# A change to a kernel

A Trainium2 kernel in raw Bass. Each change is traced through the code before it is run; then its result is given, and at the end why.

## The inputs

From the reference program:

~~~python
kernel_name = 'mk_hybrid_d2_jaxref_r4_5d9b63'
~~~

The reference program's inputs, by name, type and shape:

~~~text
L0_attn_a_x: float32 [8, 512, 256]
L0_attn_a_W_q: float32 [256, 256]
L0_attn_a_W_k: float32 [256, 256]
L0_attn_a_W_v: float32 [256, 256]
L0_attn_a_W_o: float32 [256, 256]
L0_attn_a_W_down_kv: float32 [256, 64]
L0_attn_a_W_up_k: float32 [64, 256]
L0_attn_a_W_up_v: float32 [64, 256]
L0_attn_b_Wqkv: float32 [256, 768]
L0_attn_b_Wo: float32 [256, 256]
L0_ffn_Wg: float32 [256, 256]
L0_ffn_bg: float32 [256]
L0_ffn_We: float32 [8, 256, 256]
L0_ffn_be: float32 [8, 256]
L1_attn_a_qkv_w: float32 [768, 256]
L1_attn_a_out_w: float32 [256, 256]
L1_attn_a_out_b: float32 [256]
L1_attn_b_w_dk: float32 [256, 128]
L1_attn_b_b_dk: float32 [128]
L1_attn_b_w_dv: float32 [256, 128]
L1_attn_b_b_dv: float32 [128]
L1_attn_b_w_uk: float32 [128, 256]
L1_attn_b_b_uk: float32 [256]
L1_attn_b_w_uv: float32 [128, 256]
L1_attn_b_b_uv: float32 [256]
L1_attn_b_w_o: float32 [256, 256]
L1_attn_b_b_o: float32 [256]
L1_ffn_Wr: float32 [256, 8]
L1_ffn_W1: float32 [8, 256, 1024]
L1_ffn_W2: float32 [8, 1024, 256]
~~~

## The kernel

This version passes the check below. Parts that the changes do not touch are left out, as marked.

~~~python
from contextlib import ExitStack
import numpy as np
import concourse.bass as bass
from concourse import mybir
F32, BF16, F16 = mybir.dt.float32, mybir.dt.bfloat16, mybir.dt.float16
I32, U32 = mybir.dt.int32, mybir.dt.uint32
ALU, ACT, AX = mybir.AluOpType, mybir.ActivationFunctionType, mybir.AxisListType
P = 128
NB, S, D = 8, 512, 256
H, HD = 16, 16
E = 8
F = 1024
# ... lines 13 to 30 left out
RANK_TILES = 8
HALF_W = 2 * F
X_SCALE, W1_TOP, W2_TOP = 16.0, 4.0, 16384.0
XPLACES = 3
RANKED = [range(0, 1), range(1, 2), range(2, 4), range(4, 6), range(6, 8)]
def dispatch(pool, g, rows, xe, tiles, scattered, paced_by=None):
    for n, i in enumerate(tiles):
        if paced_by:
            pool.wait_ge(paced_by, n + 1)
        pool.indirect_dma_start(out=xe, out_offset=bass.IndirectOffsetOnAxis(ap=g["slot"][:, i:i + 1], axis=0),
                                in_=rows[:, i, :], in_offset=None, bounds_check=xe.shape[0] - 1,
                                oob_is_err=False).then_inc(scattered, 16)
def routed_small(nc, g, ins, results):
# ... lines 44 to 46 left out
    with ExitStack() as ctx:
# ... lines 48 to 56 left out
        we, be = sb("we", [P, 2, E * D], F32), sb("be", [P, E * D], F32)
# ... lines 58 to 78 left out
        slots_ready, te_ready = sem("slots_ready"), sem("tile_experts_ready")
        scattered = [sem(f"dispatched{h}") for h in range(2)]
# ... lines 81 to 93 left out
        def _(pool):
# ... lines 95 to 97 left out
            for h in range(2):
                pool.wait_ge(slots_ready, h + 1)
                dispatch(pool, g, XN, xe[h], range(HALF_TILES * h, HALF_TILES * h + HALF_TILES), scattered[h],
# ... lines 101 to 106 left out
        def _(sp):
            sp.dma_start(wg[:, :, :], ins["wg"]).then_inc(gate_loaded, 16)
            sp.dma_start(bg[:, :], ins["bg"]).then_inc(gate_loaded, 16)
            def load(n):
                half, rows = place(n)
                if n % EXPERT_TILES == 0:
                    sp.wait_ge(scattered[half], 16 * HALF_TILES)
# ... lines 114 to 129 left out
        def _(pe):
# ... lines 131 to 150 left out
            def count(h):
                pe.wait_ge(oh_ready, h + 1)
                flat = ohb[:, :, :].rearrange("p t e -> p (t e)")
                pe.matmul(psR[:, :, :].rearrange("p t e -> p (t e)"), g["before"][:, :], flat, start=True,
                          stop=True).then_inc(counted, 1)
                pe.matmul(psC[:, :, :].rearrange("p t e -> p (t e)"), g["ones"][:, :], flat, start=True,
                          stop=True).then_inc(counted, 1)
# ... lines 158 to 174 left out
            for q in range(1, NQ):
                turn_normal(q)
                score(q - 1)
                if q == NQ // 2 + 1:
                    count(0)
            score(NQ - 1)
            pe.wait_ge(l_taken, 2 * NQ)
            count(1)
# ... lines 183 to 193 left out
        def _(act):
# ... lines 195 to 205 left out
            def exps(q):
                for t in range(4):
                    i = 4 * q + t
                    act.wait_ge(top_done, i * 3 + 4 - t % 2)
                    if i >= 2:
                        act.wait_ge(exp_done, i - 1)
                    act.activation(ex[:, t % 2, :], lg[:, i // 2 % 4, t % 2, :], ACT.Exp, bias=ntop[:, i:i + 1],
                                   accum_out=sums[:, i:i + 1]).then_inc(exp_done, 1)
# ... lines 214 to 222 left out
            for q in range(NQ):
# ... lines 224 to 227 left out
                exps(q)
# ... lines 229 to 233 left out
        def _(dve):
# ... lines 235 to 262 left out
            def slots(h):
# ... lines 264 to 284 left out
                dve.tensor_copy(slot[:, ts], rank[:, :]).then_inc(slots_ready, 1)
# ... lines 286 to 315 left out
class Results:
# ... lines 317 to 323 left out
    def gather(self, pool, q, paced_by=None, start=0):
        g = self.g
        for n, i in enumerate(range(4 * q, 4 * q + 4)):
# ... lines 327 to 358 left out
def routed_large(nc, g, ins, last_layer):
    X, XN, slot, rows = g["X"], g["XN"], g["slot"], g["rows"]
    token = TOKEN_LAST if last_layer else TOKEN
    to = ins["out"] if last_layer else g["next_rows"]
    WIDTH = D if last_layer else D + 2
    MV, RSTD, con = g["MV"], g["RSTD"], g["con"]
    GT = RANK_TILES
    FC = F // P
    QT = CAP // P
    with ExitStack() as ctx:
# ... lines 369 to 376 left out
        TOPS, SPREAD = slice(2 * GT * E, 2 * GT * E + P), slice(2 * GT * E + P, 2 * GT * E + P + 2)
        wg, xnT = sb("wg", [P, 2, 32], F32), sb("xnT", [P, 2, 2, S], F32)
        lgT = sb("lgT", [P, 2, P], F32)
        lg, rk = sb("lg", [P, NT, E], F32), sb("rk", [P, GT, E], F32)
        over = sb("over", [P, GT, E], F32)
        ohb = sb("ohb", [P, GT, E], BF16)
        tots, incs = ({n: sb(f"{of}{n}", [P, E, n + 1], F32) for n in (4, GT)} for of in ("tot", "inc"))
        resets = {4: con["resets_carry4"], GT: con["resets_carry"]}
# ... lines 385 to 391 left out
            power, inverse, wscale = sb("power", [P, 2], F32), sb("inverse", [P, 2], F32), sb("wscale", [P, 2, 2], F32)
            ones2 = sb("ones2", [2, P], F32)
        xin, xT = sb("xin", [P, XPLACES, QT, ROW_W], F32), sb("xT", [P, 2, 2, 2, S], F16)
        xnn, gate = sb("xnn", [P, 2, QT, D], F32), sb("gate", [P, 2, QT], F32)
        hT = sb("hT", [P, 2, FC, S], F16)
        y, st = sb("y", [P, 2, QT, D + 2], F32), sb("st", [P, QT, 6], F32)
        scattered, slots_ready = sem("scattered"), sem("slots_ready")
        gate_loaded, root, rstd_done, xn_ready = sem("gate_loaded"), sem("root"), sem("rstd_done"), sem("xn_ready")
        n_ready, n_taken = sem("normal_turned"), sem("normal_taken")
        wg_cleared, s_ready, s_taken = sem("gate_cleared"), sem("scores_ready"), sem("scores_taken")
        l_ready, l_taken = sem("logits_ready"), sem("logits_taken")
        oh_ready, counted, steps = sem("one_hot_ready"), sem("counted"), sem("steps")
        shifted, exp_done, gated = sem("shifted"), sem("exp_done"), sem("gated")
        w_loaded = [sem(f"w_loaded{i}") for i in range(2)]
        x_loaded = [sem(f"x_loaded{i}") for i in range(XPLACES)]
        sent = [sem(f"sent{i}") for i in range(2)]
        kept, xnn_ready = sem("kept"), sem("tokens_normal")
        y_added, y_stats, y_done = sem("y_added"), sem("y_stats"), sem("y_done")
        t_ready, t_taken = sem("t_ready"), sem("t_taken")
        h_ready, y_ready = sem("h_ready"), sem("y_ready")
        x_high, h_high, h_taken = sem("x_high"), sem("h_high"), sem("h_taken")
        gates_scaled = sem("gates_scaled")
        w_tops, tops_turned, tops_masked, tops_spread = (sem(n) for n in ("w_tops", "tops_turned", "tops_masked",
                                                                          "tops_spread"))
        scales_ready, w_high, w_scaled = sem("scales_ready"), sem("w_high"), sem("w_scaled")
        w_first, w_split, ones2_set = sem("w_first"), sem("w_split"), sem("ones2_set")
        w_kept = [sem(f"w_kept{i}") for i in range(2)]
        block = ctx.enter_context(nc.Block())
        def tiles_of(n):
            return slice(4 * RANKED[n][0], 4 * RANKED[n][-1] + 4)
        def piece(of, k):
            return of[:, k // 2, k % 2 * HALF_W // 2:(k % 2 + 1) * HALF_W // 2]
        def low_part(eng, e, k, done):
            p = e % 2
            eng.wait_ge(w_high, 4 * e + k + 1)
            eng.wait_ge(w_scaled, 4 * e + k + 1)
            eng.tensor_tensor(piece(w16[:, p, 1], k), piece(w32[:, p], k), piece(w16[:, p, 0], k), ALU.subtract).then_inc(
                done, 1)
        @block.gpsimd
        def _(pool):
            if not last_layer:
                pool.memset(ones2[:, :], 1.0).then_inc(ones2_set, 1)
            pool.memset(wg[:, :, :], 0.0).then_inc(wg_cleared, 1)
            pool.wait_ge(g["cleared"], 16 * g["clears"])
            for n in range(len(RANKED)):
                pool.wait_ge(slots_ready, n + 1)
                dispatch(pool, g, rows, g["cap_xe"], range(NT)[tiles_of(n)], scattered)
            pool.wait_ge(kept, 16 * NB)
            for e in range(E):
                if not last_layer and e + 1 < E:
                    for k in range(4):
                        low_part(pool, e + 1, k, w_split)
                for t in range(QT):
                    pool.wait_ge(y_added if last_layer else y_done, e * QT + (t + 1))
                    pool.indirect_dma_start(
                        out=to, out_offset=bass.IndirectOffsetOnAxis(ap=xin[:, e % XPLACES, t, token:token + 1].bitcast(I32), axis=0),
                        in_=y[:, e % 2, t, 0:WIDTH], in_offset=None, bounds_check=T - 1, oob_is_err=False).then_inc(
                            sent[e % 2], 16)
        @block.sync
        def _(sp):
            def weights(e, p):
                if last_layer:
                    sp.dma_start(w16[:, p], g["w_parts"][e]).then_inc(w_loaded[p], 16)
                    return
                sp.dma_start(w32[:, p, 0, :].rearrange("p (c f) -> p c f", c=2), ins["w1"][e]).then_inc(w_loaded[p], 16)
                sp.dma_start(w32[:, p, 1, :].rearrange("p (f d) -> p f d", d=D), ins["w2"][e]).then_inc(w_loaded[p], 16)
            def keep_parts(e, p):
                if e == 0:
                    sp.wait_ge(w_first, 4)
                else:
                    sp.wait_ge(w_split, 4 * e)
                sp.dma_start(g["w_parts"][e], w16[:, p]).then_inc(w_kept[p], 16)
            def tokens(e):
                place, before = e % XPLACES, e - XPLACES
                if before >= 0:
                    sp.wait_ge(sent[before % 2], 16 * QT * (before // 2 + 1))
                sp.dma_start(xin[:, place, :, :], g["cap_xe"][e * CAP:(e + 1) * CAP, :].rearrange(
                    "(q p) d -> p q d", p=P)).then_inc(x_loaded[place], 16)
            sp.wait_ge(wg_cleared, 1)
            sp.dma_start(wg[:, :, 0:E], ins["wg"]).then_inc(gate_loaded, 16)
# ... lines 472 to 477 stand in the diff
            for e in range(XPLACES):
                tokens(e)
            if last_layer:
# ... lines 481 to 488 stand in the diff
                    if e + 2 < E:
                        weights(e + 2, e % 2)
                    if XPLACES <= e + 2 < E:
                        tokens(e + 2)
                for p in range(2):
                    sp.wait_ge(w_kept[p], 16 * (E // 2))
            sp.wait_ge(kept, 16 * NB)
            for p in range(2):
                sp.wait_ge(sent[p], 16 * QT * (E // 2))
        @block.tensor
        def _(pe):
            def turn_normal(q):
                pe.wait_ge(xn_ready, 4 * q + 4)
                for c in range(2):
                    if q:
                        pe.wait_ge(n_taken, 2 * q + (c - 1))
                    for t in range(4):
                        last = pe.transpose(psT[:, c, t * P:(t + 1) * P], XN[:, 4 * q + t, c * P:(c + 1) * P], g["ident"][:, :])
                    last.then_inc(n_ready, 1)
            def score(q):
                pe.wait_ge(n_taken, 2 * q + 2)
                if q >= 2:
                    pe.wait_ge(s_taken, q - 1)
                for c in range(2):
                    for t in range(4):
                        last = pe.matmul(psY[32 * t:32 * t + 32, q % 2, 0:P], wg[:, c, :], xnT[:, q % 2, c, t * P:(t + 1) * P],
                                         start=(c == 0), stop=(c == 1))
                last.then_inc(s_ready, 1)
            def turn_scores(q):
                pe.wait_ge(s_taken, q + 1)
                if q >= 2:
                    pe.wait_ge(l_taken, q - 1)
                pe.transpose(psY[:, q % 2, P:2 * P], lgT[:, q % 2, :], g["ident"][:, :]).then_inc(l_ready, 1)
            def count(n):
                width = 4 * len(RANKED[n]) * E
                pe.wait_ge(oh_ready, n + 1)
                flat = ohb[:, 0:width // E, :].rearrange("p t e -> p (t e)")
                pe.matmul(psS[:, 0:width], g["before"][:, :], flat, start=True, stop=True).then_inc(counted, 1)
                pe.matmul(psS[:, width:2 * width], g["ones"][:, :], flat, start=True, stop=True).then_inc(counted, 1)
            def turn_tops(e):
                pe.wait_ge(w_tops, 2 * e + 2)
                pe.transpose(psS[0:2, TOPS], wtop[:, e % 2, :], g["ident"][:, :]).then_inc(tops_turned, 1)
            def spread_tops(e):
                if e == 0:
                    pe.wait_ge(ones2_set, 1)
                pe.wait_ge(tops_masked, e + 1)
                pe.matmul(psS[:, SPREAD], ones2[:, :], diag[:, :], start=True, stop=True).then_inc(tops_spread, 1)
            turn_normal(0)
            pe.wait_ge(gate_loaded, 16)
            score(0)
            for q in range(NB):
# ... lines 540 to 550 stand in the diff
                for c in range(2):
                    if not (isinstance(n, int) and n == 0):
                        pe.wait_ge(t_taken, n * 2 + (c - 1))
                    for t in range(QT):
                        last = pe.transpose(psT[:, c, t * P:(t + 1) * P], xnn[:, p, t, c * P:(c + 1) * P], g["ident"][:, :])
                    last.then_inc(t_ready, 1)
            PRODUCTS = ((0, 0), (0, 1), (1, 0))
            def inner(j, p):
                n = j * 2 + p
                if last_layer:
                    pe.wait_ge(w_loaded[p], j * 16 + 16)
                elif n == 0:
                    pe.wait_ge(w_first, 4)
                else:
                    pe.wait_ge(w_split, 4 * n)
                pe.wait_ge(t_taken, n * 2 + 2)
                for f in range(FC):
                    if n * FC + f >= 3:
                        pe.wait_ge(h_taken, n * FC + f - 2)
                    for c in range(2):
                        for wp, xp in PRODUCTS:
                            last = pe.matmul(psH[:, (n * FC + f) % 3, :], w1s[p][wp][:, c, f * P:(f + 1) * P],
                                             xT[:, p, xp, c, :], start=(c + wp + xp == 0), stop=(c + wp == 2))
                    last.then_inc(h_ready, 1)
            def outer(j, p):
                n = j * 2 + p
                if n == 0:
                    pe.wait_ge(l_taken, NB)
                pe.wait_ge(h_taken, n * FC + FC)
                for t in range(QT):
                    if not (n == 0 and t < 2):
                        pe.wait_ge(y_added, n * QT + (t - 1))
                    for f in range(FC):
                        for hp, wp in PRODUCTS:
                            last = pe.matmul(psY[:, t % 2, 0:D], hT[:, hp, f, t * P:(t + 1) * P], w2s[p][wp][:, f, :],
                                             start=(f + hp + wp == 0), stop=(f + hp == FC))
                    last.then_inc(y_ready, 1)
                    if not last_layer and n + 2 < E and t >= 2:
                        (turn_tops if t == 2 else spread_tops)(n + 2)
            if not last_layer:
                for e in range(2):
                    turn_tops(e)
                    spread_tops(e)
            turn(0, 0)
            def pair(j, more):
                inner(j, 0)
                turn(j, 1)
                outer(j, 0)
                inner(j, 1)
                if more:
                    turn(j + 1, 0)
                outer(j, 1)
            pair(0, True)
            for j in range(1, E // 2 - 1):
                pair(j, True)
            pair(E // 2 - 1, False)
        @block.scalar
        def _(act):
            act.activation(RSTD[:, 1, :], MV[:, :, 1], ACT.Sqrt, bias=g["eps"][:, :]).then_inc(root, 1)
            def exps(n):
                some = over[:, 0:4 * len(RANKED[n]), :]
                act.wait_ge(shifted, n + 1)
                act.activation(some, some, ACT.Exp).then_inc(exp_done, 1)
            for q in range(NB):
                for c in range(2):
                    act.wait_ge(n_ready, 2 * q + (c + 1))
# ... lines 617 to 629 stand in the diff
                    act.activation(xT[:, n % 2, 0, c, :], psT[:, c, :], ACT.Copy, scale=X_SCALE).then_inc(x_high, 1)
            def high_part(e, k):
                p = e % 2
                if k == 0:
                    act.wait_ge(scales_ready, e + 1)
                    if e >= 2:
                        act.wait_ge(y_ready, (e - 1) * QT)
                        act.wait_ge(w_kept[p], 16 * (e // 2))
                act.activation(piece(w16[:, p, 0], k), piece(w32[:, p], k), ACT.Copy,
                               scale=wscale[:, p, k // 2:k // 2 + 1]).then_inc(w_high, 1)
            def scaled(e, k):
                p = e % 2
                act.activation(piece(w32[:, p], k), piece(w32[:, p], k), ACT.Copy,
                               scale=wscale[:, p, k // 2:k // 2 + 1]).then_inc(w_scaled, 1)
            if not last_layer:
                for k in range(4):
                    high_part(0, k)
                    scaled(0, k)
            take(0)
            for n in range(E):
                for f in range(FC):
                    act.wait_ge(h_ready, n * FC + (f + 1))
                    if n and f == 0:
                        act.wait_ge(y_ready, n * QT)
                    act.activation(hT[:, 0, f, :], psH[:, (n * FC + f) % 3, :], ACT.Relu).then_inc(h_high, 1)
                    if not last_layer and n + 1 < E:
                        (high_part if f % 2 == 0 else scaled)(n + 1, f // 2)
                if n + 1 < E:
                    take(n + 1)
        @block.vector
        def _(dve):
            done = [0]
            def link(ins_):
                done[0] += 1
                ins_.then_inc(steps, 1)
                dve.wait_ge(steps, done[0])
            def over_experts(ap, n):
                return ap.unsqueeze(2).to_broadcast([P, n, E])
            def over_tiles(ap, n):
                return ap.unsqueeze(1).to_broadcast([P, n, E])
            def normalise(q):
                for i in range(4 * q, 4 * q + 4):
                    dve.tensor_scalar(XN[:, i, :], X[:, i, :], MV[:, i, 0:1], RSTD[:, 0, i:i + 1], ALU.subtract,
                                      ALU.mult).then_inc(xn_ready, 1)
            def logits(q):
                dve.wait_ge(l_ready, q + 1)
                dve.tensor_copy(lg[:, 4 * q:4 * q + 4, :], psY[:, q % 2, P:2 * P].rearrange(
                    "p (t e) -> p t e", t=4)[:, :, 0:E]).then_inc(l_taken, 1)
            def one_hot(n):
                ts, m = tiles_of(n), 4 * len(RANKED[n])
                dve.wait_ge(l_taken, RANKED[n][-1] + 1)
                link(dve.tensor_reduce(top[:, ts], lg[:, ts, :], AX.X, ALU.max))
                dve.tensor_tensor(over[:, 0:m, :], lg[:, ts, :], over_experts(top[:, ts], m), ALU.subtract).then_inc(shifted, 1)
                link(dve.tensor_tensor(rk[:, 0:m, :], lg[:, ts, :], over_experts(top[:, ts], m), ALU.is_ge))
                link(dve.tensor_tensor(rk[:, 0:m, :], rk[:, 0:m, :], over_tiles(con["down8"], m), ALU.mult))
                link(dve.tensor_reduce(best[:, ts], rk[:, 0:m, :], AX.X, ALU.max))
                dve.tensor_tensor(ohb[:, 0:m, :], over_tiles(con["down8"], m), over_experts(best[:, ts], m),
                                  ALU.is_equal).then_inc(oh_ready, 1)
                link(dve.tensor_scalar(base[:, ts], best[:, ts], -float(CAP), float(CAP * E), ALU.mult, ALU.add))
                if n:
                    before = 4 * len(RANKED[n - 1])
                    link(dve.tensor_copy(tots[m][:, :, 0:1], incs[before][:, :, before:before + 1]))
            def slots(n):
                ts, m = tiles_of(n), 4 * len(RANKED[n])
                tot, inc = tots[m], incs[m]
                dve.wait_ge(exp_done, n + 1)
                link(dve.tensor_reduce(sums[:, ts], over[:, 0:m, :], AX.X, ALU.add))
                dve.reciprocal(rows[:, ts, GATE], sums[:, ts]).then_inc(gated, 1)
                dve.wait_ge(counted, 2 * n + 2)
                link(dve.tensor_copy(tot[:, :, 1:m + 1], psS[:, m * E:2 * m * E].rearrange("p (t e) -> p e t", e=E)))
                link(dve.tensor_tensor_scan(inc[:, :, :].rearrange("p e t -> p (e t)"), resets[m],
                                            tot[:, :, :].rearrange("p e t -> p (e t)"), 0.0, ALU.mult, ALU.add))
                link(dve.tensor_tensor(tot[:, :, :], inc[:, :, :], tot[:, :, :], ALU.subtract))
                link(dve.tensor_tensor(rk[:, 0:m, :], psS[:, 0:m * E].rearrange("p (t e) -> p t e", e=E),
                                       tot[:, :, 1:m + 1].rearrange("p e t -> p t e"), ALU.add))
                link(dve.tensor_tensor(rk[:, 0:m, :], rk[:, 0:m, :], ohb[:, 0:m, :], ALU.mult))
                link(dve.tensor_reduce(rank[:, ts], rk[:, 0:m, :], AX.X, ALU.add))
                link(dve.tensor_scalar(keep[:, ts], rank[:, ts], float(CAP), BIG, ALU.is_ge, ALU.mult))
                link(dve.tensor_tensor(rank[:, ts], rank[:, ts], base[:, ts], ALU.add))
                dve.wait_ge(gated, n + 1)
                dve.tensor_tensor(slot[:, ts], rank[:, ts], keep[:, ts], ALU.add).then_inc(slots_ready, 1)
# ... lines 711 to 715 left out
            link(dve.memset(tots[4 * len(RANKED[0])][:, :, 0:1], 0.0))
# ... lines 717 to 721 left out
            for n, batches in enumerate(RANKED):
                for q in batches:
                    logits(q)
                    if q == batches[-1]:
# ... lines 726 to 729 left out
            def normal_tokens(e):
                p, x = e % 2, e % XPLACES
                dve.wait_ge(x_loaded[x], e // XPLACES * 16 + 16)
# ... lines 733 to 774 left out
            def outputs(n):
                p = n % 2
                for t in range(QT):
# ... lines 778 to 782 left out
                    dve.scalar_tensor_tensor(y[:, p, t, 0:D], psY[:, t % 2, 0:D], gate[:, p, t:t + 1],
                                             xin[:, n % XPLACES, t, 0:D],
# ... lines 785 to 829 left out
         "before": sb("before", [P, P], BF16), "ones": sb("ones", [P, P], BF16),
# ... lines 831 to 877 left out
def prepare(nc, g, w, folded):
# ... lines 879 to 883 left out
    with ExitStack() as ctx:
        X, MV = g["X"], g["MV"]
        before = ctx.enter_context(nc.sbuf_tensor("before_f", [P, P], F32))
# ... lines 887 to 907 left out
        def _(sp):
            def load_tokens(batches):
                for q in batches:
                    sp.dma_start(X[:, 4 * q:4 * q + 4, :], w["x"][q]).then_inc(x_loaded[q], 16)
            for (grp, names), batches in zip(groups.items(), (range(2), range(2, 5), range(5, NB))):
                for n in names:
                    sp.dma_start(t[n][tuple(slice(None) for _ in SHAPES[n])], w[n]).then_inc(loaded[grp], 16)
                load_tokens(batches)
# ... lines 916 to 920 left out
            for i, n in enumerate(BANKS):
# ... lines 922 to 929 left out
        def _(pe):
            pe.wait_ge(loaded["a"], 16 * len(groups["a"]))
            for i, n in enumerate(("wkT", "wvT")):
# ... lines 933 to 955 left out
            for i, (up, b) in enumerate((("uk", "bdk"), ("uv", "bdv"))):
# ... lines 957 to 994 left out
            dve.tensor_copy(g["before"][:, :], before[:, :])
def mha_layer(nc, g, ins, decay, scale, project_q, biased, aside=(), results=None):
# ... lines 997 to 1069 left out
    with ExitStack() as ctx:
# ... lines 1071 to 1391 left out
        def _(act):
# ... lines 1393 to 1436 left out
            for i, (o, c, v) in enumerate(CHAINS):
# ... lines 1438 to 1700 left out
def single_head_layer(nc, g, ins, results):
# ... lines 1702 to 1704 left out
    with ExitStack() as ctx:
# ... lines 1706 to 1821 left out
        def _(act):
# ... lines 1823 to 1839 left out
            def exps(b, qt):
                n = b * 4 + qt
                W = (qt + 1) * P
                act.wait_ge(nm_done, n + 1)
                if not (isinstance(n, int) and n < 2):
                    act.wait_ge(p_ready, n - 1)
                if not (isinstance(n, int) and n < 4):
                    act.wait_ge(rec_done, n - 3)
                act.activation(pr[:, qt % 2, 0:W], sc[:, qt % 2, 0:W], ACT.Exp, bias=nm[:, qt:qt + 1], scale=scale,
                               accum_out=total[:, qt:qt + 1]).then_inc(exp_done, 1)
# ... lines 1850 to 1858 left out
            exps(0, 0)
            exps(0, 1)
            def body(b, p, last=False):
# ... lines 1862 to 1867 left out
                exps(b, 2)
                take_probs(b, 1)
                ahead(2)
                exps(b, 3)
# ... lines 1872 to 1876 left out
                if not last:
                    exps(b + 1, 0)
                    exps(b + 1, 1)
# ... lines 1880 to 2067 left out
~~~

## The check

Each version is built for the chip and then run in the instruction-level simulator with its race detector on. The run must end, and the outputs must be finite and agree with the reference within bounds. A version can fail by a data race, a semaphore race, a deadlock, NaN or inf, wrong values, a read of memory that it has not written, or a refusal by the build. The simulator fills memory that was never written with NaN and refuses most reads of bytes that still belong to an earlier tile.

## Change 1, to the kernel above

~~~diff
--- before.py
+++ after.py
@@ -472,6 +472,7 @@
             for p in range(2):
                 weights(p, p)
             for q in range(NB):
+                sp.wait_ge(scattered, 16 * GT * q)
                 keep_rows = to[4 * q * P:(4 * q + 4) * P, :].rearrange("(t p) d -> p t d", p=P)
                 sp.dma_start(keep_rows, rows[:, 4 * q:4 * q + 4, 0:WIDTH]).then_inc(kept, 16)
             sp.wait_ge(scattered, 16 * NT)
@@ -481,8 +482,8 @@
                 for e in range(2, E):
                     sp.wait_ge(y_ready, (e - 2) * QT + QT)
                     weights(e, e % 2)
-                    if e >= XPLACES:
-                        tokens(e)
+                    if e + 1 < E:
+                        tokens(e + 1)
             else:
                 for e in range(E):
                     keep_parts(e, e % 2)
@@ -540,11 +541,11 @@
                 if q + 1 < NB:
                     turn_normal(q + 1)
                 turn_scores(q)
+                for n, batches in enumerate(RANKED):
+                    if q == batches[-1]:
+                        count(n)
                 if q + 1 < NB:
                     score(q + 1)
-                for n, batches in enumerate(RANKED):
-                    if q == min(batches[-1] + (len(batches) > 1), NB - 1):
-                        count(n)
             def turn(j, p):
                 n = j * 2 + p
                 pe.wait_ge(xnn_ready, n * QT + QT)
@@ -617,13 +618,14 @@
                     if c == 0 and q >= 2:
                         act.wait_ge(s_ready, q - 1)
                     act.copy(xnT[:, q % 2, c, :], psT[:, c, :]).then_inc(n_taken, 1)
+                for n, batches in enumerate(RANKED):
+                    if q == batches[-1] + 1:
+                        exps(n)
                 act.wait_ge(s_ready, q + 1)
                 if q >= 2:
                     act.wait_ge(l_ready, q - 1)
                 act.copy(lgT[:, q % 2, :], psY[:, q % 2, 0:P]).then_inc(s_taken, 1)
-                for n, batches in enumerate(RANKED):
-                    if q == min(batches[-1] + 1, NB - 1):
-                        exps(n)
+            exps(len(RANKED) - 1)
             def take(n):
                 for c in range(2):
                     act.wait_ge(t_ready, n * 2 + (c + 1))
~~~

### Trace

1. The diff, in order.
 - SP keep loop: adds `sp.wait_ge(scattered, 16 * GT * q)` before each `keep_rows` store; semaphores `scattered`, `kept`.
 - SP last-layer loop: `tokens(e)` for e >= 3 becomes `tokens(e + 1)` while e + 1 < 8; `xin`, `x_loaded`, `sent`.
 - PE: `count(n)` moves before `score(q + 1)`, at q equal to `batches[-1]`; `psS`, `ohb`, `counted`.
 - ACT: `exps(n)` moves ahead of the `lgT` copy at `batches[-1] + 1`, and the last `exps` follows the loop; `over`, `exp_done`.

2. Can each new SP wait be met? `GT = RANK_TILES` = 8, so the thresholds for q = 0..7 are 0, 128, 256, 384, 512, 640, 768, 896. The increments come from `dispatch(pool, g, rows, g["cap_xe"], range(NT)[tiles_of(n)], scattered)`, 16 per tile. `RANKED` covers batches 0, 1, 2-3, 4-5, 6-7, giving 4 + 4 + 8 + 8 + 8 = 32 tiles. The total is 512, which agrees with eight batches of 512 tokens in tiles of 128 and with the later `sp.wait_ge(scattered, 16 * NT)`.

3. q = 0 passes at once, and q = 4 needs all 512. At q = 5 the wait asks for 640. Does another producer add to `scattered`? It is created locally by `sem("scattered")`; no other printed line of `routed_large` increments it, and Pool calls dispatch over `RANKED` once. The value stays at 512, so SP never passes q = 5.

4. What follows from that stop? `kept` has received five increments, 80. Pool then stands at `pool.wait_ge(kept, 16 * NB)`, which needs 128. SP also never reaches `tokens(0)`, so `x_loaded` cannot advance and DVE's `normal_tokens` waits on it. The loop stands outside the `if last_layer` branch, so the first large layer already stops.

5. Are the intermediate waits sound as well? At q = 1 the value 128 is meant to be tiles 0 to 7. Tile 8 is issued after `slots_ready` reaches 3, with no wait on tile 7's completion or on SP. DMA completion is not FIFO, and the Trainium skill's DMA page warns that DMAs in flight sharing one semaphore can fill each other's count. So a later tile's increments could meet 128 or 256, which is a possible semaphore race. The `keep_rows` store reads `rows` rather than the dispatch destination, so this wait supplies no data it needs. Whether this is reported before the stop depends on how increments are ordered by the detector.

6. Does the token move overwrite live data? At e = 2, `tokens(3)` targets place 0 and waits on `sent[0]` >= 16 * QT, the scatters of expert 0. At e = 4, `tokens(5)` waits on `sent[0]` for expert 2; at e = 6, `tokens(7)` waits for expert 4 on the same semaphore. Experts 3 to 7 are each loaded once. The wait inside `tokens` covers expert e - 2, whose outputs the enclosing `y_ready` wait already requires, so there is no circular need here.

7. Can the earlier count block PE? For n = 2, q = 3: `count(2)` needs `oh_ready` 3, so DVE needs logits 3, which come from `turn_scores(3)` just before it. `score(4)` is not required for those. For n = 4, q = 7 is the last trip, as before. `count` writes `psS`, while `score` writes `psY`. Its reuse of `psS` after the previous `slots` rests partly on DVE call order in omitted lines 726 to 729, so nothing is charged there.

8. Can the earlier exps block ACT? n = 0 runs at q = 1 after both `n_taken` increments of that trip. `shifted` 1 needs the scores of batch 0, and ACT copied `lgT` for batch 0 in the previous trip. PE's `turn_scores(0)` needs only that copy. n = 2 runs at q = 4 on batches 2 and 3, both already copied. n = 4 runs once after the loop; its batch-7 copy is ahead of it. No added cycle appears in the printed lines.

9. Two faults stand. The shared-count race at 128 is possible earlier, but tile 8 depends on later ranking work and the intended increments normally arrive first. The wait for 640 against a supply of 512 fails on every schedule and leaves SP, Pool and the expert stage stuck. The forecast is a hang at the q = 5 wait, with a semaphore-race report as the alternative.

Verdict before the run: it deadlocks (chance of passing: 2 in 100).

### Result

The version failed with a semaphore race.

~~~text
SemaphoreRace: Pool (I-27388) increments semaphore 109:experts3x_scattered from 128 to 144 and is not ordered after SP (I-27684)'s wait for it >= 128, which can be met by Pool (I-27362) (incremented it to 16), Pool (I-27365) (incremented it to 32), Pool (I-27368) (incremented it to 48), Pool (I-27371) (incremented it to 64), Pool (I-27375) (incremented it to 80), Pool (I-27378) (incremented it to 96), Pool (I-27381) (incremented it to 112), Pool (I-27384) (incremented it to 128) and also by Pool (I-27365) (incremented it to 32), Pool (I-27368) (incremented it to 48), Pool (I-27371) (incremented it to 64), Pool (I-27375) (incremented it to 80), Pool (I-27378) (incremented it to 96), Pool (I-27381) (incremented it to 112), Pool (I-27384) (incremented it to 128) and this update: on hardware the wait may pass after either.
~~~

## Trying a fix

Step 5 found the reported race: SP's wait for 128 on `scattered` stands beside Pool's update from 128 to 144. Step 3's 640 against 512 is the same line's second fault. A repair must supply a count that no later dispatch can help meet; only the total `16 * NT` does.

~~~diff
--- before.py
+++ after.py
@@ -472,9 +472,8 @@
             for p in range(2):
                 weights(p, p)
+            sp.wait_ge(scattered, 16 * NT)
             for q in range(NB):
-                sp.wait_ge(scattered, 16 * GT * q)
                 keep_rows = to[4 * q * P:(4 * q + 4) * P, :].rearrange("(t p) d -> p t d", p=P)
                 sp.dma_start(keep_rows, rows[:, 4 * q:4 * q + 4, 0:WIDTH]).then_inc(kept, 16)
-            sp.wait_ge(scattered, 16 * NT)
             for e in range(XPLACES):
                 tokens(e)
~~~

All 32 dispatches are needed for 512, and none follows, so the partial waits and the impossible 640 are both gone. The stores still follow the dispatches. Pool issues every dispatch before it waits on `kept`, so no printed cycle appears. The remaining risk is the earlier `tokens(e + 1)` wait on `sent`, which likely relies on a left-out DVE wait before `y` is rewritten, and the moved counts beside left-out DVE order. Chance of passing: 86 in 100.

The patched version passed the check.

The run confirms that waiting for the full count of 512 removes both the race and the hang; the patched version was not run on a chip. It adds more order than needed: no store may start until all 32 dispatches have landed, so the overlap of stores and dispatches is given up. "A repair must supply a count" on `scattered` is too strong: `slots_ready`, raised in order by the vector queue, could pace the stores instead. The forecast's DVE wait before `y` is rewritten is a guess at left-out lines.

## Why change 1 failed

The deciding rule is that an increment which a wait did not count must be ordered after the wait or after the increments that it counted. Pool's dispatch loop gives neither. The DMA page of the Trainium skill has the physical ground: up to 16 engines raise the semaphore for one DMA, and they finish independently. Before the change, SP waited on `scattered` for the total alone, which leaves no later increment to stand in.

The second fault has a plainer rule: a wait must not ask for more than its producers supply.

On a chip the wait could pass early, but the guarded store reads `rows`, which the dispatch only reads too, and the original kernel stored with no wait there. The race itself would therefore corrupt nothing. The hang at q = 5 (640 asked, 512 supplied) would still stop the chip; not run.

The trace in hindsight. Step 9 went wrong in its ranking. Step 5 had found the race, with the missing order between tile 8 and SP. Step 9 then set it behind the hang because "the intended increments normally arrive first".

That assumed the detector judges arrival times. It judges order: in this run tile 8 raised the count after the first eight, and it was still reported. The sequence could be read from the code as well. Tile 8 needs `slots_ready` 3 and nothing from SP's keep loop, while SP reaches the wait that stops it only after `scattered` has met the full total at q = 4. Tile 8's increment therefore precedes any hang.

The arithmetic of steps 2 to 4 holds. That hang is a second fault which the failing run did not report, and the patched version lacks it, since its one wait on `scattered` asks for exactly what the dispatches supply.

To carry over. When a change waits for part of the total on a semaphore that several DMAs share, check that each later DMA on it is issued only after the wait passes, or only after the DMAs that the wait counts have completed. If neither holds, expect a semaphore race even when the counts normally arrive in order, and ahead of any hang that needs a larger count.
